# A change to a kernel

A Trainium2 kernel in raw Bass. Each change is traced through the code before it is run; then its result is given, and at the end why.

## The inputs

The reference program's inputs, by name, type and shape:

~~~text
x: float32 [4096, 256]
adj: int32 [4096, 4096]
L0_gnn_W_self: float32 [256, 256]
L0_gnn_b_self: float32 [256]
L0_gnn_W_nb: float32 [256, 256]
L0_gnn_b_nb: float32 [256]
L0_gnn_W_comb: float32 [512, 256]
L0_gnn_b_comb: float32 [256]
L0_ffn_Wg: float32 [256, 8]
L0_ffn_bg: float32 [8]
L0_ffn_W1: float32 [8, 256, 256]
L0_ffn_b1: float32 [8, 256]
L0_ffn_W2: float32 [8, 256, 256]
L0_ffn_b2: float32 [8, 256]
~~~

## The kernel

This version passes the check below. Parts that the changes do not touch are left out, as marked.

~~~python
from contextlib import ExitStack
import concourse.bass as bass
from concourse import mybir
ALU = mybir.AluOpType
ACT = mybir.ActivationFunctionType
AX = mybir.AxisListType
F32 = mybir.dt.float32
F16 = mybir.dt.float16
F8 = mybir.dt.float8e4
BF16 = mybir.dt.bfloat16
I32 = mybir.dt.int32
U32 = mybir.dt.uint32
P = 128
Q = 32
G = P // Q
EPS = 1e-5
XS = 2.0 ** 11
def gnn_moe_kernel(nc, x, adj, W_self, b_self, W_nb, b_nb, W_comb, b_comb, Wg, bg, W1, b1, W2, b2, out):
    N, D = x.shape
    E, _, H = W1.shape
    NT = N // P
    B = 4
    NG = NT // B
    KT = D // P
    NQ = N // G
    TT = 2 * P
    CAP = N // 2 + TT
    EH = (N + E * (TT - 1)) // TT
    ET = 2 * EH
    DUM = EH - N // TT
    PART = E * CAP + DUM * TT
    RW = 2 * D + 4
    assert D == H == 2 * P and N % (G * P) == 0 and E == 8 and B == 4
    xs_dram = nc.dram_tensor("dispatched", (2 * PART, RW), F16, kind="Internal").ap()
    yp_dram = nc.dram_tensor("pair_out", (2 * N, D), F32, kind="Internal").ap()
# ... lines 36 to 40 left out
    with ExitStack() as ctx:
        def sb(name, shape, dt):
            return ctx.enter_context(nc.sbuf_tensor(name, shape, dt))
        def sem(name):
            return ctx.enter_context(nc.semaphore(name))
        bank = [ctx.enter_context(nc.psum_tensor(f"bank{i}", [P, 512], F32)) for i in range(8)]
# ... lines 47 to 133 left out
        NQT = N // 2 // TT
# ... lines 135 to 145 left out
        def cut_setup(n):
            cuts[0] += n
            assert cuts[0] <= 2 * E * KT * H
            return setup_mem[:, cuts[0] - n:cuts[0]]
# ... lines 150 to 159 left out
        def cut(n):
            cuts[1] += n
            assert cuts[1] <= 8 * NQ
            return ring[:, cuts[1] - n:cuts[1]]
        R = 4
# ... lines 165 to 172 left out
        Y = len(yin)
# ... lines 174 to 191 left out
        s_adj = [sem(f"adj_loaded{i}") for i in range(4)]
        s_mD, s_mA, s_T, s_mm = sem("mask_by_vector"), sem("mask_by_scalar"), sem("mask_transposed"), sem("neighbours_summed")
        s_dg, s_ts, s_x1, s_s2, s_ve2, s_rs2 = (sem(n) for n in (
            "degree_chain", "acc_read", "x1_made", "stats2_chain", "variance2", "rstd2"))
        s_xh2, s_hi2, s_lo2, s_tp2, s_xT2, s_lgp = (sem(n) for n in (
            "normalised2", "hi2", "lo2", "transposed2", "transposed2_copied", "logits_product"))
        s_lg = sem("logits")
# ... lines 199 to 214 left out
            def __init__(self, eng, s, base):
                self.eng, self.s, self.base, self.n = eng, s, base, 0
            def __call__(self, ins):
                self.n += 1
                ins.then_inc(self.s, 1)
                self.eng.wait_ge(self.s, self.base + self.n)
        def flat(a, t):
            return a[:, at(t), :].rearrange("p o n -> p (o n)")
        def spread(a, n=B):
            return a[:, :].rearrange("p (o e) -> p o e", o=1).to_broadcast((P, n, E))
        def at(t, n=1):
            return slice(t, t + n) if isinstance(t, int) else bass.ds(t, n)
        def div(t, u, known, lag, n):
            return (known - lag) // n if known is not None else (unroll[0] // n) * kreg[0] + (u - lag) // n
        kreg, unroll = [None], [B]
        AGG, EVAC, X1, NORM, LOGIT, SCORE, HOT, SLOT = 3, 4, 5, 6, 7, 8, 11, 13
        PA, PZ, PT, PL, PR = 1, 2, 4, 5, 10
        EMAX, ESCALE, ESPLIT, PM = 2, 3, 4, 1
        GATE_STEPS = NT + SLOT - B + 1
        def steps(eng, step, peel, end, total=None, tail=0):
            run(eng, step, None, end)
        def run(eng, step, loops, end, n=B, done=0):
            for t in range(done, end):
                step(t, t, t)
        LAST_RANKS, EARLY_PE, EARLY_DVE = NT + PR - B, 2, 1
        TAB1 = 7
        def live(known, lag, total=None):
            total = NT if total is None else total
            return known is None or 0 <= known - lag < total
        def write_pad(eng, h, e):
            row = eng.value_load(padrow[0:1, h, e:e + 1], min_val=0, max_val=2 * PART - TT)
            eng.dma_start(xs_dram[bass.ds(row, TT), :].rearrange("(p s) n -> p s n", s=2),
                          pad[:, :, :].to_broadcast((P, 2, RW))).then_inc(s_padw[h], 16)
        HI_DVE, LO_DVE = 24, 24
        def z_row(t):
            return z_hi[:, at(t), 0:D].rearrange("p o d -> p (o d)")
        def hi_made(eng, t):
            if t < HI_DVE:
                eng.wait_ge(s_hiA, t + 1)
            else:
                eng.wait_ge(s_hiD, t - HI_DVE + 1)
        def lo_made(eng, t):
            if t < LO_DVE:
                eng.wait_ge(s_loP, t + 1)
            else:
                eng.wait_ge(s_loD, t - LO_DVE + 1)
        def load_experts(eng, held, lags, t, u, known):
            kept = {j: r for j, r in held.get("tiles", {}).items() if u > 0}
            held["tiles"] = {}
            for lag in lags:
                if live(known, lag, ET):
                    held[lag] = kept.get(u - lag)
                    if held[lag] is None:
                        held[lag] = eng.value_load(tab[0:1, 1, at(t - lag)], min_val=0, max_val=E - 1)
                    kept[u - lag] = held[lag]
            held["tiles"] = {j: r for j, r in kept.items() if j > u - max(lags)}
        XCUT = (0, 1, 2, 4, 6, NG)
        def load_x(eng, i, quadrants):
            a, b = XCUT[i:i + 2]
            for g in quadrants:
                eng.dma_start(x_sb[Q * g:Q * g + Q, B * a:B * b, :].rearrange("p (k e) d -> p k (e d)", e=B),
                              x_v[g, a:b].rearrange("k c n -> c k n")).then_inc(s_x[i], 16)
        def apart(eng):
            eng.nop(nofuse=True)
        block = ctx.enter_context(nc.Block())
        @block.sync
        def _(sp):
            for i in range(len(XCUT) - 1):
                load_x(sp, i, (0, 1))
            def load_adj(t):
                s = 2 * (t % 2)
                if t >= 2:
                    sp.wait_ge(s_mD, t - 1)
                for g in range(G):
                    sp.dma_start(stage[Q * g:Q * g + Q, s], adj_v[t // B, t % B, g, :, 0:2, :]).then_inc(s_adj[s], 16)
            def load_expert(k):
                if k:
                    sp.wait_ge(s_el, 2 * k)
                for w, m in enumerate((W1, W2)):
                    sp.dma_start(wst[:, w], m[k].rearrange("(t p) n -> p t n", p=P)).then_inc(s_ew, 16)
            def write_dummy(i):
                q = i // DUM * PART + E * CAP + i % DUM * TT
                sp.dma_start(xs_dram[q:q + TT, :].rearrange("(p s) n -> p s n", s=2),
                             pad[:, :, :].to_broadcast((P, 2, RW))).then_inc(s_dum, 16)
            for t in range(NT):
                if t == 2:
                    for w, b_ in enumerate((b_self, b_nb)):
                        sp.dma_start(bcol[:, w, :], b_.rearrange("(t p) -> p t", p=P), allow_slow_non_contiguous=True).then_inc(s_small, 16)
                    sp.dma_start(wg_f[:, :, :], Wg.rearrange("(t p) n -> p t n", p=P)).then_inc(s_small, 16)
                    sp.dma_start(const_bc[:, :], b_comb.rearrange("(o n) -> o n", o=1).to_broadcast((P, D))).then_inc(s_small, 16)
                    sp.dma_start(bg_bc[:, :], bg.rearrange("(o n) -> o n", o=1).to_broadcast((P, E))).then_inc(s_small, 16)
                    load_expert(0)
                    sp.wait_ge(s_pad, 2)
                if t >= 7 and t % B == 3:
                    load_expert((t - 3) // B)
                load_adj(t)
                if 4 <= t < 4 + 2 * DUM:
                    write_dummy(t - 4)
            sp.wait_ge(s_tab, 2)
            for e in range(E):
                write_pad(sp, 0, e)
            sp.wait_ge(s_dum, 32 * DUM)
            sp.wait_ge(s_mA, NT)
            sp.wait_ge(s_mD, NT)
            def part_written(h):
                sp.wait_ge(s_padw[h], 16 * E)
                sp.wait_ge(s_sc[h], 16 * NT)
            def load_rows(t, u, known):
                if known == 0:
                    part_written(0)
                if known == EH:
                    part_written(1)
                a = u % R
                if known is None or known >= R:
                    sp.wait_ge(s_etp, t - R + 1)
                    sp.wait_ge(s_idc, t - R + 1)
                    apart(sp)
                row = sp.value_load(tab[0:1, 0, at(t)], min_val=0, max_val=2 * PART - TT)
                sp.dma_start(erow[:, a], xs_dram[bass.ds(row, TT), :].rearrange("(p s) n -> p s n", s=2)).then_inc(s_er[a], 16)
                if known == R - 1:
                    sp.wait_ge(s_mm, NT)
                    sp.dma_start(b2_bc[:, :, :].rearrange("p e n -> p (e n)"),
                                 b2.rearrange("(o e) n -> o (e n)", o=1).to_broadcast((P, E * H))).then_inc(s_b2, 16)
                if known in PADS:
                    if known == PADS[0]:
                        sp.wait_ge(s_tab, 4)
                    write_pad(sp, 1, PADS.index(known))
                if known in PAIRS:
                    load_pairs(PAIRS.index(known))
            PADS = range(7, 7 + E)
            PAIRS = range(EH + 7, EH + 7 + 2 * Y, 2)
            def load_pairs(k):
                first = k < NG // 2
                if k in (0, NG // 2):
                    for a in range(R):
                        sp.wait_ge(s_ysc[a], 32 * -(-((EH if first else ET) - a) // R))
                if not first:
                    sp.wait_ge(s_o2, B * (k - Y + 1))
                sp.dma_start(yin[k % Y].rearrange("p e k n -> p (e k n)"), yp_v[k]).then_inc(s_yl[k % Y], 16)
            run(sp, load_rows, ((4, 5), (6, 7)), ET)
            for k in range(NG // 2, NG):
                load_pairs(k)
            for k in range(NG // 2, NG):
                sp.wait_ge(s_o2, NT // 2 + (B - 1) * (k - NG // 2 + 1))
                sp.wait_ge(s_pa, 2 * (k - NG // 2 + 1))
                for g in range(G):
                    sp.dma_start(out_v[g, k], x_sb[Q * g:Q * g + Q, B * k:B * k + B, :].rearrange("p e d -> p (e d)")).then_inc(s_out, 16)
            sp.wait_ge(s_out, 16 * G * NG)
        @block.gpsimd
        def _(pool):
            gp = nc.gpsimd
            gp.iota(diff[:, :], [[1, P]], base=0, channel_multiplier=-1).then_inc(s_io, 1)
            gp.memset(mhalf[:, :], -0.5).then_inc(s_io, 1)
            small = dict(channel_multiplier=0, allow_small_or_imprecise_dtypes=True)
            gp.iota(iota8[:, :], [[1, E]], base=0, **small).then_inc(s_io, 1)
            gp.iota(region[:, :, :], [[PART, 2], [0, NG // 2], [CAP, E]], base=0, **small).then_inc(s_io, 1)
            gp.iota(q256[:, :], [[TT, N // 2 // TT]], base=0, **small).then_inc(s_iot, 1)
            gp.iota(tio[:, :], [[1, EH]], base=0, **small).then_inc(s_iot, 1)
            gp.iota(tior[:, :, :], [[PART, 2], [TT, EH]], base=0, **small).then_inc(s_iot, 1)
            gp.iota(row32[:, :, D:D + 1], [[2 * B * P, NG], [2, B], [0, 1]], base=0, channel_multiplier=2 * B).then_inc(s_io, 1)
            pool.wait_ge(s_io, 5)
            gp.memset(pad[:, :, :], 0.0).then_inc(s_pad, 1)
            pool.wait_ge(s_pad, 1)
            gp.iota(pad32[:, D:D + 1], [[0, 1]], base=2 * N, channel_multiplier=1).then_inc(s_pad, 1)
            pool.wait_ge(s_pad, 2)
            for g in range(G):
                if g:
                    pool.wait_ge(s_gi, g)
                gp.iota(gidx[Q * g:Q * g + Q, :], [[0, 1]], base=g, channel_multiplier=4 * B).then_inc(s_gi, 1)
            pool.wait_ge(s_gi, G)
            def rstd(k):
                pool.wait_ge(s_ve, k + 1)
                gp.tensor_tensor(rs[:, at(B * k, B)], ve[:, at(B * k, B)], mhalf[:, :], ALU.pow).then_inc(s_rs, 1)
                pool.wait_ge(s_rs, k + 1)
                gp.tensor_tensor(nbx[:, at(B * k, B)], mean[:, at(B * k, B)], rs[:, at(B * k, B)], ALU.mult).then_inc(s_nb, 1)
            def gather(t):
                s = 2 * (t % 2) + 1
                if t >= 2:
                    pool.wait_ge(s_mA, t - 1)
                for b in (2, 3):
                    gp.indirect_dma_start(
                        out=stage[:, s, b - 2, :], out_offset=None, in_=adj_q[:, :],
                        in_offset=bass.IndirectOffsetOnAxis(ap=gidx[:, 0:1], axis=0),
                        element_offset=(b * NQ + t // B * P + t % B) * N).then_inc(s_adj[s], 16)
            def dispatch(t):
                pool.wait_ge(s_lo2, t + 1)
                pool.wait_ge(s_hi2, t + 1)
                pool.wait_ge(s_slot, t // B + 1)
                for c in range(2):
                    gp.indirect_dma_start(
                        out=xs_dram[:, :], out_offset=bass.IndirectOffsetOnAxis(ap=slot[:, t, c:c + 1], axis=0),
                        in_=rows_f[:, t, :].bitcast(F16), in_offset=None).then_inc(s_sc[t // (NT // 2)], 16)
            def lo(t):
                hi_made(pool, t)
                apart(pool)
                gp.tensor_tensor(flat(z_lo, t), xh[:, t % 4, :], z_row(t), ALU.subtract).then_inc(s_loP, 1)
            rstd(0)
            rstd(1)
            for t in range(LO_DVE):
                if t % B == 0 and t // B + 2 < NG:
                    rstd(t // B + 2)
                lo(t)
                if t in (5, 13):
                    gather(t // 8)
            pool.dma_start(b1c[:, :, :], b1.rearrange("e (t p) -> p e t", p=P), allow_slow_non_contiguous=True).then_inc(s_b12, 16)
            pool.wait_ge(s_pad, 2)
            sent = 0
            for s in range(GATE_STEPS + 1):
                if 0 <= s - X1 < NT:
                    t = s - X1
                    pool.wait_ge(s_ve2, t + 1)
                    gp.tensor_tensor(rs[:, t:t + 1], ve[:, t:t + 1], mhalf[:, 0:1], ALU.pow).then_inc(s_rs2, 1)
                if s + 2 < NT:
                    gather(s + 2)
                for _ in range(1 if s < NT - 2 else 2):
                    if sent < B * ((s - SLOT) // B + 1):
                        dispatch(sent)
                        sent += 1
            def scatter(t, u, known):
                a = u % R
                pool.wait_ge(s_idc, t + 1)
                pool.wait_ge(s_ey, t + 1)
                apart(pool)
                for s in range(2):
                    gp.indirect_dma_start(
                        out=yp_dram[:, :], out_offset=bass.IndirectOffsetOnAxis(ap=enum[:, a, s:s + 1], axis=0),
                        in_=ysb[:, a, s, :], in_offset=None, bounds_check=2 * N - 1, oob_is_err=False).then_inc(s_ysc[a], 16)
            steps(pool, scatter, 1, ET, ET)
            for k in range(NG // 2, NG):
                for c in range(2):
                    pool.wait_ge(s_ps, 2 * (k - NG // 2) + c + 1)
                    if c:
                        pool.wait_ge(s_pa, 2 * (k - NG // 2) + 1)
                    gp.tensor_tensor(x_sb[:, B * k + B - 1, :], x_sb[:, B * k + B - 1, :], yin[k % Y][:, B - 1, c, :], ALU.add).then_inc(s_pa, 1)
        @block.scalar
        def _(act):
            sc = nc.scalar
            for i in range(len(XCUT) - 1):
                load_x(act, i, (2, 3))
            for w, m in enumerate((W_self, W_nb)):
                act.dma_start(wraw[:, w], m.rearrange("(t p) n -> p t n", p=P)).then_inc(s_w, 16)
            act.dma_start(wraw[:, 2:4].rearrange("p w t n -> p (w t) n"),
                          W_comb.rearrange("(t p) n -> p t n", p=P)).then_inc(s_w, 16)
            act.wait_ge(s_cst, 1)
            sc.activation(unused[:, :], m100[:, :], ACT.Sigmoid)
            def masks(t, u, known):
                s = 2 * (u % 2) + 1
                act.wait_ge(s_adj[s], 32 * (div(t, u, known, 0, 2) + 1))
                if known is None or known >= 2:
                    act.wait_ge(s_T, t - 1)
                apart(act)
                sc.activation(mask[:, u % 2, 2:4, :], stage[:, s], ACT.Sigmoid, bias=m100[:, 0:1], scale=200.0,
                              saturate=False).then_inc(s_mA, 1)
            for t in range(NT):
                if t >= 4:
                    lo_made(act, t - 4)
                if t % B == 0:
                    act.wait_ge(s_nb, t // B + 1)
                sc.activation(xh[:, t % 4, :], flat(x_sb, t), ACT.Identity, bias=nbx[:, at(t)],
                              scale=rs[:, at(t)]).then_inc(s_xh, 1)
                if 0 < t <= HI_DVE:
                    act.wait_ge(s_xh, t)
                    sc.copy(z_row(t - 1), xh[:, (t - 1) % 4, :]).then_inc(s_hiA, 1)
            masks(0, 0, 0)
            for w in range(2):
                act.wait_ge(s_wtp, w + 1)
                sc.copy(wT[:, w].rearrange("p t n -> p (t n)"), wps[w][:, :]).then_inc(s_wtc, 1)
            masks(1, 1, 1)
            act.wait_ge(s_scw, 1)
            for w in range(KT):
                sc.activation(wf[:, 0, w, :], fold[w][:, :], ACT.Copy, scale=scw[:, 0:1]).then_inc(s_wfh, 1)
            def main_step(t, u, known):
                if live(known, AGG):
                    j, r = t - AGG, (u - AGG) % 4
                    act.wait_ge(s_dg, 2 * j + 2)
                    sc.activation(row16[:, at(j), 0:D].rearrange("p o d -> p (o d)"), acc[r % 2][:, 0:D], ACT.Copy, scale=rdeg[:, r:r + 1]).then_inc(s_agh, 1)
                if live(known, EVAC):
                    act.wait_ge(s_atp, t - EVAC + 1)
                    if known is None or known - EVAC >= 1:
                        act.wait_ge(s_zp, t - EVAC)
                    apart(act)
                    sc.copy(aT[:, :], etp16[0]).then_inc(s_aev, 1)
                if live(known, LOGIT):
                    act.wait_ge(s_tp2, t - LOGIT + 1)
                    if known is None or known - LOGIT >= 1:
                        act.wait_ge(s_lgp, t - LOGIT)
                    apart(act)
                    sc.copy(xT[:, :], tp2[:, :]).then_inc(s_xT2, 1)
                if live(known, NORM):
                    act.wait_ge(s_xh2, t - NORM + 1)
                    apart(act)
                    sc.copy(row16[:, at(t - NORM), 0:D].rearrange("p o d -> p (o d)"), xh[:, (u - NORM) % 2, :]).then_inc(s_hi2, 1)
                if live(known, 0) and known not in (0, 1):
                    masks(t, u, known)
                if u % B == ESPLIT % B and live(known, ESPLIT):
                    expert_hi(div(t, u, known, ESPLIT, B))
            def expert_hi(k):
                act.wait_ge(s_es, k + 1)
                for w in range(2):
                    sc.activation(w12[:, at(k), w, 0].rearrange("p o t n -> p (o t n)"), wst[:, w].rearrange("p t n -> p (t n)"),
                                  ACT.Copy, scale=s12[:, w:w + 1]).then_inc(s_eh, 1)
            act.wait_ge(s_cp, 1)
            steps(act, main_step, 3, NT + LOGIT, tail=1)
            act.wait_ge(s_wd, 1)
            sc.activation(wexp[:, :], wdif[:, :], ACT.Exp).then_inc(s_wx, 1)
            sc.activation(unused[:, :], m100[:, :], ACT.Gelu)
            def expert_step(t, u, known):
                if known == TAB1:
                    act.wait_ge(s_tab, 4)
                ex = act.value_load(tab[0:1, 1, at(t)], min_val=0, max_val=E - 1)
                if known is None or known >= 2:
                    act.wait_ge(s_elo, t - 1)
                for h in range(KT):
                    act.wait_ge(s_ehp, 2 * t + h + 1)
                    sc.activation(ehid[:, u % 2, h, :], hps[2 * (u % 2) + h][:, 0:TT], ACT.Gelu,
                                  bias=b1c[:, bass.ds(ex, 1), h], scale=sc1[:, bass.ds(ex, 1)]).then_inc(s_eg, 1)
                act.wait_ge(s_eg, 2 * t + 2)
                if known is None or known >= 2:
                    act.wait_ge(s_eyp, t - 1)
                sc.activation(ehl[:, u % 2, 0].rearrange("p t n -> p (t n)"), ehid[:, u % 2].rearrange("p t n -> p (t n)"),
                              ACT.Copy, scale=shs[:, bass.ds(ex, 1)]).then_inc(s_ehi, 1)
            act.wait_ge(s_tab, 2)
            act.wait_ge(s_b12, 16)
            steps(act, expert_step, 2, ET, ET)
            for k in range(NG // 2):
                act.wait_ge(s_o2, B * k + B)
                for g in range(G):
                    act.dma_start(out_v[g, k], x_sb[Q * g:Q * g + Q, B * k:B * k + B, :].rearrange("p e d -> p (e d)")).then_inc(s_out, 16)
            act.wait_ge(s_wm, 1)
            for k in range(NG // 2, NG):
                act.wait_ge(s_yl[k % Y], 16 * (k // Y + 1))
                for c in range(2):
                    sc.activation(yin[k % Y][:, B - 1, c, :], yin[k % Y][:, B - 1, c, :], ACT.Copy,
                                  scale=wts[:, c, B * k + B - 1:B * k + B]).then_inc(s_ps, 1)
        @block.vector
        def _(dve):
            v = nc.vector
            def stats_a(k):
                for e in range(B):
                    v.bn_stats(st6[:, e, :], flat(x_sb, B * k + e)).then_inc(s_st, 1)
                dve.wait_ge(s_st, 2 * B * k + B)
                for e in range(B):
                    if e == 0:
                        apart(dve)
                    v.bn_aggr(mv[:, e, :], st6[:, e, :]).then_inc(s_st, 1)
                dve.wait_ge(s_st, 2 * B * (k + 1))
                v.tensor_scalar(mean[:, at(B * k, B)], mv[:, :, 0], -1.0, None, ALU.mult)
                v.tensor_scalar(ve[:, at(B * k, B)], mv[:, :, 1],
                                EPS, XS ** -2, ALU.add, ALU.mult).then_inc(s_ve, 1)
            def powers(ch, out_, inv, mx):
                ch(v.tensor_scalar(mx, mx, 1e-30, None, ALU.max))
                ch(v.tensor_scalar(out_.bitcast(U32), mx.bitcast(U32), 0x7F800000, None, ALU.bitwise_and))
                ch(v.reciprocal(inv, out_))
            dve.wait_ge(s_io, 5)
            v.tensor_scalar(identf[:, :], diff[:, :], 0.0, None, ALU.is_equal).then_inc(s_idt, 1)
            v.tensor_scalar(ident[:, :], diff[:, :], 0.0, None, ALU.is_equal).then_inc(s_idt, 1)
            v.tensor_scalar(upper[:, :], diff[:, :], 0.0, None, ALU.is_gt).then_inc(s_idt, 1)
            v.memset(ones[:, :], 1.0).then_inc(s_idt, 1)
            v.memset(m100[:, :], -100.0).then_inc(s_cst, 1)
            v.memset(onesE[:, :], 1.0).then_inc(s_cst, 1)
            v.memset(z_hi[:, :, D:D + 1], 1.0).then_inc(s_cst, 1)
            v.memset(base[:, :, :], 0.0)
            v.memset(carry[:, :], 1.0).then_inc(s_cst, 1)
# ... lines 578 to 584 left out
            def masks(t, u, known):
                s = 2 * (u % 2)
                if known is None or known >= 2:
                    dve.wait_ge(s_T, t - 1)
                dve.wait_ge(s_adj[s], 64 * (div(t, u, known, 0, 2) + 1))
                apart(dve)
                v.tensor_scalar(mask[:, u % 2, 0:2, :], stage[:, s], 0.0, None, ALU.is_gt, saturate=False).then_inc(s_mD, 1)
            def mask_transpose(t, u, known):
                dve.wait_ge(s_mD, t + 1)
                dve.wait_ge(s_mA, t + 1)
                if known is None or known >= 4:
                    dve.wait_ge(s_mm, t - 3)
                v.transpose(maskT32[u % 4], mask32[u % 2]).then_inc(s_T, 1)
            for t in range(HI_DVE, NT):
# ... lines 599 to 634 left out
            def main_step(t, u, known):
# ... lines 636 to 642 left out
                if live(known, AGG):
                    g_, p, q = t - AGG, acc[(u - AGG) % 2], (u - AGG) % 4
                    dve.wait_ge(s_mm, g_ + 1)
                    v.tensor_scalar(sdeg[:, q:q + 1], p[:, D:D + 1], 1.0, None, ALU.max).then_inc(s_dg, 1)
                    dve.wait_ge(s_dg, 2 * g_ + 1)
# ... lines 648 to 663 left out
                if live(known, X1):
# ... lines 665 to 671 left out
                    v.tensor_scalar(ve[:, at(j)], mv2[:, r, 1:2], EPS, XS ** -2, ALU.add, ALU.mult).then_inc(s_ve2, 1)
                if live(known, 0) and known not in (0, 1):
                    masks(t, u, known)
                    mask_transpose(t, u, known)
                if u % B == EMAX % B and live(known, EMAX):
                    expert_max(div(t, u, known, EMAX, B))
                if u % B == ESCALE % B and live(known, ESCALE):
                    expert_scales(div(t, u, known, ESCALE, B))
                if u % B == ESPLIT % B and live(known, ESPLIT):
                    expert_lo(div(t, u, known, ESPLIT, B))
                if live(known, SCORE):
                    i = t - SCORE
                    dve.wait_ge(s_lgp, i + 1)
                    v.scalar_tensor_tensor(lg[:, (u - SCORE) % B, :], lbank[(u - SCORE) % 2][:, 0:E], scw[:, 3:4], bg_bc[:, :],
                                           ALU.mult, ALU.add).then_inc(s_lg, 1)
                if u % B == HOT % B and live(known, HOT):
                    choose(div(t, u, known, HOT, B))
                if u % B == SLOT % B and live(known, SLOT):
                    slots(div(t, u, known, SLOT, B))
                if known in (NT - 3, NT - 2, NT - 1):
                    table(0, known - NT + 3)
            def expert_max(k):
                dve.wait_ge(s_ew, 32 * (k + 1))
                dve.wait_ge(s_b12, 16)
                for w in range(2):
                    v.tensor_reduce(emx[:, w:w + 1], wst[:, w].rearrange("p t n -> p (t n)"), AX.X, ALU.max, apply_absolute_value=True)
                v.tensor_reduce(emx[:, 2:3], flat(b1c, k), AX.X, ALU.max, apply_absolute_value=True).then_inc(s_emx, 1)
            def expert_scales(k):
                dve.wait_ge(s_emr, k + 1)
                ch = Chain(dve, s_ech, 5 * k)
                v.tensor_copy(ecl[:, 0:2], emr[:, 0:2])
                ch(v.tensor_copy(ecl[:, 2:3], emr[:, 2:3]))
                ch(v.scalar_tensor_tensor(ecl[:, 2:3], emr[:, 0:1], float(D), ecl[:, 2:3], ALU.mult, ALU.add))
                powers(ch, ep2[:, :], ein[:, :], ecl[:, :])
                v.tensor_scalar(sc1[:, at(k)], ep2[:, 0:1], 2.0 ** -14 / XS, None, ALU.mult)
                v.tensor_scalar(shs[:, at(k)], ein[:, 2:3], 2.0 ** 14, None, ALU.mult)
                v.scalar_tensor_tensor(sc2[:, at(k)], ep2[:, 2:3], 2.0 ** -28, ep2[:, 1:2], ALU.mult, ALU.mult)
                v.tensor_scalar(s12[:, :], ein[:, 0:2], 2.0 ** 14, None, ALU.mult).then_inc(s_es, 1)
            def expert_lo(k):
                dve.wait_ge(s_eh, 2 * k + 2)
                for w in range(2):
                    v.scalar_tensor_tensor(w12[:, at(k), w, 1].rearrange("p o t n -> p (o t n)"),
                                           wst[:, w].rearrange("p t n -> p (t n)"), s12[:, w:w + 1],
                                           w12[:, at(k), w, 0].rearrange("p o t n -> p (o t n)"),
                                           ALU.mult, ALU.subtract).then_inc(s_el, 1)
# ... lines 717 to 740 left out
            HN = 6 + B - 1
            def slots(k):
                dve.wait_ge(s_rkp, k + 1)
                ch = Chain(dve, s_sl, 3 * k)
                ch(v.tensor_tensor(rk[:, :, :], rbank[:, 0:B * E].rearrange("p (b e) -> p b e", b=B),
                                   region[:, at(k), :].to_broadcast((P, B, E)), ALU.add))
                v.tensor_copy(cntt[:, at(k), :].rearrange("p o e -> p (o e)"), tbank)
                for c in range(2):
                    last = v.tensor_tensor(pick[:, c], hot[:, c], rk[:, :, :], ALU.mult)
                ch(last)
                ch(v.tensor_reduce(slotf[:, :, :], pick[:, :, :, :], AX.X, ALU.add))
                v.tensor_copy(slot[:, at(B * k, B), :].rearrange("p t c -> p c t"), slotf[:, :, :]).then_inc(s_slot, 1)
            TCH = (0, 3, 6)
            def table(h, part):
                ch = Chain(dve, s_tch, TCH[part] + 7 * h)
                count, mine = cntt[:, NG // 2 * (h + 1) - 1, :], slice(EH * h, EH * h + EH)
                if part == 0:
                    dve.wait_ge(s_iot, 3)
                    ch(v.tensor_tensor(cmpq[:, :, :], count.rearrange("p (e o) -> p e o", o=1).to_broadcast((P, E, NQT)),
                                       q256[:, :].rearrange("p (o q) -> p o q", o=1).to_broadcast((P, E, NQT)), ALU.is_gt))
                    ch(v.tensor_reduce(nti[:, :], cmpq[:, :, :], AX.X, ALU.add))
                    v.tensor_scalar(coef[:, :], nti[:, :], -float(TT), float(CAP), ALU.mult, ALU.add)
                    ch(v.tensor_tensor_scan(cinc[:, :], onesE[:, :], nti[:, :], 0.0, ALU.mult, ALU.add))
                if part == 1:
                    ch(v.tensor_tensor(tge[:, :, :], tio[:, :].rearrange("p (t o) -> p t o", o=1).to_broadcast((P, EH, E)),
                                       spread(cinc, EH), ALU.is_ge))
                    ch(v.tensor_reduce(texp[:, mine], tge[:, :, :], AX.X, ALU.add))
                    ch(v.tensor_tensor(tge[:, :, :], tge[:, :, :], spread(coef, EH), ALU.mult))
                if part == 2:
                    ch(v.tensor_reduce(tjmp[:, :], tge[:, :, :], AX.X, ALU.add))
                    v.tensor_tensor(tab[:, 0, mine], tior[:, h, :], tjmp[:, :], ALU.add)
                    v.tensor_scalar(tab[:, 1, mine], texp[:, mine], float(E - 1), None, ALU.min)
                    v.tensor_tensor(padrow[:, h, :], count, region[:, NG // 2 * h, :], ALU.add).then_inc(s_tab, 2)
            steps(dve, main_step, 4, NT + HOT - B + 1, tail=1)
            v.tensor_tensor(wdif[:, :], m12[:, :, 1], m12[:, :, 0], ALU.subtract).then_inc(s_wd, 1)
            def mix_weights():
                dve.wait_ge(s_wx, 1)
                ch = Chain(dve, s_wc, 0)
                ch(v.tensor_scalar(wden[:, :], wexp[:, :], 1.0, None, ALU.add))
                ch(v.reciprocal(wts[:, 0, :], wden[:, :]))
                v.tensor_tensor(wts[:, 1, :], wexp[:, :], wts[:, 0, :], ALU.mult).then_inc(s_wm, 1)
            expert_of = {}
            def expert_step(t, u, known):
                if known == TAB1:
                    dve.wait_ge(s_tab, 4)
                load_experts(dve, expert_of, (1, 3), t, u, known)
                if live(known, 0, ET):
                    dve.wait_ge(s_etp, t + 1)
                    if known is None or known >= 2:
                        dve.wait_ge(s_ehp, 2 * t - 2)
                    v.tensor_copy(exT[:, u % 2, :], etp16[u % 2]).then_inc(s_exT, 1)
                if live(known, 3, ET):
                    j, a, ex = t - 3, (u - 3) % R, expert_of[3]
                    if known == 3:
                        dve.wait_ge(s_b2, 16)
                    dve.wait_ge(s_eyp, j + 1)
                    if known is None or known - 3 >= R:
                        dve.wait_ge(s_ysc[a], 32 * div(t, u, known, 3, R))
                    v.scalar_tensor_tensor(ysb[:, a, :, :], fold[(u - 3) % 2][:, :].rearrange("p (s n) -> p s n", s=2),
                                           sc2[:, bass.ds(ex, 1)], b2_bc[:, bass.ds(ex, 1), :].to_broadcast((P, 2, H)),
                                           ALU.mult, ALU.add).then_inc(s_ey, 1)
                if live(known, 1, ET):
                    j, r, ex = t - 1, (u - 1) % 2, expert_of[1]
                    dve.wait_ge(s_ehi, j + 1)
                    v.scalar_tensor_tensor(ehl[:, r, 1].rearrange("p t n -> p (t n)"), ehid[:, r].rearrange("p t n -> p (t n)"),
                                           shs[:, bass.ds(ex, 1)], ehl[:, r, 0].rearrange("p t n -> p (t n)"),
                                           ALU.mult, ALU.subtract).then_inc(s_elo, 1)
                    a = (u - 1) % R
                    if known is None or known - 1 >= R:
                        dve.wait_ge(s_ysc[a], 32 * div(t, u, known, 1, R))
                    v.scalar_tensor_tensor(enum[:, a, :], erow32[:, a, :, D + 1], texp[:, at(j)], erow32[:, a, :, D],
                                           ALU.not_equal, ALU.add).then_inc(s_idc, 1)
                if known == 2:
                    mix_weights()
                if known in (3, 4, 5):
                    table(1, known - 3)
                if known in range(COMBINE, COMBINE + NT // 2):
                    combine(known - COMBINE, 1, known - COMBINE)
            COMBINE = EH + 8
            def combine(t, n, before):
                k = t // B
                dve.wait_ge(s_yl[k % Y], 16 * (k // Y + 1))
                for c, done in ((0, s_o1), (1, s_o2)):
                    for i in range(t, t + n):
                        if c:
                            dve.wait_ge(s_o1, before + i - t + 1)
                        v.scalar_tensor_tensor(flat(x_sb, i), yin[k % Y][:, i % B, c, :], wts[:, c, at(i)], flat(x_sb, i),
                                               ALU.mult, ALU.add).then_inc(done, 1)
            for t in range(EARLY_DVE):
                expert_step(t, t, t)
            for t in range(NT + HOT - B + 1, GATE_STEPS):
                main_step(t, t, t)
            run(dve, expert_step, ((2, COMBINE // B),), ET + 3, done=EARLY_DVE)
            for k in range(NG // 2):
                combine(NT // 2 + B * k, B - 1, NT // 2 + (B - 1) * k)
        @block.tensor
        def _(pe):
            mm = nc.tensor.matmul
            PARTS = ((0, 0), (1, 0), (0, 1))
            pe.wait_ge(s_idt, 1)
            pe.wait_ge(s_w, 48)
            for w in range(2):
                for kt in range(KT):
                    for dt in range(KT):
                        last = nc.tensor.transpose(wps[w][:, kt * D + dt * P:kt * D + dt * P + P],
                                                   wraw[:, w, dt, kt * P:kt * P + P], identf[:, :])
                last.then_inc(s_wtp, 1)
            pe.wait_ge(s_wtc, 2)
            for dt in range(KT):
                for w in range(2):
                    for kt in range(KT):
                        last = mm(fold[dt][:, w * D:w * D + D], wT[:, w, kt, dt * P:dt * P + P], wraw[:, 2 + w, kt, :],
                                  start=(kt == 0), stop=(kt == KT - 1))
                last.then_inc(s_fold, 1)
            pe.wait_ge(s_bb, 2 * KT)
            for w in range(2):
                for kt in range(KT):
                    last = mm(cbank[:, 0:D], bbig[:, w, kt, :], wraw[:, 2 + w, kt, :],
                              start=(w + kt == 0), stop=(w + kt == KT))
            last.then_inc(s_cp, 1)
            pe.wait_ge(s_idt, 4)
            pe.wait_ge(s_fmx, 3)
            mm(fms, ones[:, :], fmx[:, 0:3], start=True, stop=True).then_inc(s_fmr, 1)
            def neighbours(u, half, first):
                n = NT // 2
                for i in range(n * half, n * half + n):
                    if first:
                        lo_made(pe, i)
                    a = maskT8[u % 4][:, i // B, :, i % B]
                    mm(acc[u % 2][:, 0:D + 1], a, z_hi[:, i, :], start=(i == 0), stop=False)
                    last = mm(acc[u % 2][:, 0:D], a, z_lo[:, i, :], start=False, stop=(i == NT - 1))
                return last
            def product(out_, lhs, w, first, final):
                n = 0
                for xp, wp in PARTS:
                    for kt in range(KT):
                        last = mm(out_, lhs(xp * KT + kt), w(wp, kt), start=(first and n == 0), stop=(final and n == 3 * KT - 1))
                        n += 1
                return last
            def main_step(t, u, known):
                if live(known, 0):
                    pe.wait_ge(s_T, t + 1)
                    if known is None or known >= 2:
                        pe.wait_ge(s_agl, t - 1)
                    apart(pe)
                    neighbours(u, 0, known == 0)
                if u % B == PM and live(known, PM):
                    k = div(t, u, known, PM, B)
                    pe.wait_ge(s_emx, k + 1)
                    if known is None or known - PM >= 3 * B:
                        pe.wait_ge(s_slot, k - 2)
                    mm(emr, ones[:, :], emx[:, 0:3], start=True, stop=True).then_inc(s_emr, 1)
                if live(known, PZ):
                    j = t - PZ
                    if known == PZ:
                        pe.wait_ge(s_wf, KT + 2)
                    pe.wait_ge(s_aev, j + 1)
                    if known is None or known - PZ >= 1:
                        pe.wait_ge(s_ts, j)
                    product(zb, lambda q: aT[:, (2 * KT + q) * P:(2 * KT + q) * P + P], lambda wp, kt: wf[:, wp, kt, 0:D], True, False)
                    product(zb, lambda q: aT[:, q * P:q * P + P], lambda wp, kt: wf[:, wp, kt, D:2 * D], False, True).then_inc(s_zp, 1)
                if live(known, 0):
                    neighbours(u, 1, known == 0).then_inc(s_mm, 1)
                if live(known, PA):
                    j = t - PA
                    pe.wait_ge(s_agl, j + 1)
                    if known is None or known - PA >= 1:
                        pe.wait_ge(s_aev, j)
                    apart(pe)
                    for q in range(2 * KT):
                        nc.tensor.transpose(etp16[0][:, q * P:q * P + P], row16[:, at(j), q * P:q * P + P].rearrange("p o d -> p (o d)"), ident[:, :])
                    for q in range(2 * KT):
                        z = (z_hi, z_lo)[q // KT][:, at(j), q % KT * P:q % KT * P + P].rearrange("p o d -> p (o d)")
                        last = nc.tensor.transpose(etp16[0][:, (2 * KT + q) * P:(2 * KT + q) * P + P], z, ident[:, :])
                    last.then_inc(s_atp, 1)
                if live(known, PT):
                    j = t - PT
                    pe.wait_ge(s_lo2, j + 1)
                    if known is None or known - PT >= 1:
                        pe.wait_ge(s_xT2, j)
                    apart(pe)
                    for q in range(2 * KT):
                        last = nc.tensor.transpose(tp2[:, q * P:q * P + P],
                                                   row16[:, at(j), q * P:q * P + P].rearrange("p o d -> p (o d)"), ident[:, :])
                    last.then_inc(s_tp2, 1)
                if live(known, PL):
                    j = t - PL
                    pe.wait_ge(s_xT2, j + 1)
                    if known is None or known - PL >= 2:
                        pe.wait_ge(s_lg, j - 1)
                    product(lbank[(u - PL) % 2][:, 0:E], lambda q: xT[:, q * P:q * P + P], lambda wp, kt: wg_s[:, wp, kt, :],
                            True, True).then_inc(s_lgp, 1)
                if u % B == PR % B and live(known, PR):
                    k = div(t, u, known, PR, B)
                    pe.wait_ge(s_both, k + 1)
                    pe.wait_ge(s_es, k + 3 if known is None else min(k + 3, E))
                    mm(rbank[:, 0:B * E], upper[:, :], both[:, :, :].rearrange("p b e -> p (b e)"), start=True, stop=False)
                    mm(rbank[:, 0:B * E], ones[:, :], base[:, 0:B, :].rearrange("p b e -> p (b e)"), start=False, stop=True)
                    mm(tbank, ones[:, :], base[:, B, :], start=True, stop=True).then_inc(s_rkp, 1)
            pe.wait_ge(s_idt, 2)
            pe.wait_ge(s_cst, 6)
            steps(pe, main_step, 3, LAST_RANKS)
            expert_of = {}
            def expert_step(t, u, known):
                if known == TAB1:
                    pe.wait_ge(s_tab, 4)
                if known == 1:
                    pe.wait_ge(s_lg, NT - 1)
                if known == EARLY_PE:
                    pe.wait_ge(s_slot, NG)
                load_experts(pe, expert_of, (1, 2), t, u, known)
                if live(known, 0, ET):
                    a = u % R
                    pe.wait_ge(s_er[a], 16 * (div(t, u, known, 0, R) + 1))
                    for q in range(2 * KT):
                        for s in range(2):
                            last = nc.tensor.transpose(etp16[u % 2][:, q * TT + s * P:q * TT + s * P + P],
                                                       erow[:, a, s, q * P:q * P + P], ident[:, :])
                    last.then_inc(s_etp, 1)
                if live(known, 1, ET):
                    j, r = t - 1, (u - 1) % 2
                    pe.wait_ge(s_exT, j + 1)
                    ex = expert_of[1]
                    for h in range(KT):
                        n = 0
                        for xp, wp in PARTS:
                            for kt in range(KT):
                                w = w12[:, bass.ds(ex, 1), 0, wp, kt, h * P:h * P + P].rearrange("p o n -> p (o n)")
                                last = mm(hps[2 * r + h][:, 0:TT], w, exT[:, r, (xp * KT + kt) * TT:(xp * KT + kt + 1) * TT],
                                          start=(n == 0), stop=(n == 3 * KT - 1))
                                n += 1
                        last.then_inc(s_ehp, 1)
                if live(known, 2, ET):
                    j, r = t - 2, (u - 2) % 2
                    ex = expert_of[2]
                    pe.wait_ge(s_elo, j + 1)
                    if known is None or known - 2 >= 2:
                        pe.wait_ge(s_ey, j - 1)
                    for s in range(2):
                        n = 0
                        for xp, wp in PARTS:
                            for kt in range(KT):
                                w = w12[:, bass.ds(ex, 1), 1, wp, kt, :].rearrange("p o n -> p (o n)")
                                last = mm(fold[r][:, s * H:s * H + H], ehl[:, r, xp, kt, s * P:s * P + P], w,
                                          start=(n == 0), stop=(n == 3 * KT - 1))
                                n += 1
                    last.then_inc(s_eyp, 1)
            pe.wait_ge(s_tab, 2)
            pe.wait_ge(s_el, 2 * E)
            for t in range(EARLY_PE):
                expert_step(t, t, t)
            main_step(LAST_RANKS, LAST_RANKS, LAST_RANKS)
            run(pe, expert_step, ((1, 5),), ET + 2, 2 * B, done=EARLY_PE)
_INS = ['x', 'adj', 'L0_gnn_W_self', 'L0_gnn_b_self', 'L0_gnn_W_nb', 'L0_gnn_b_nb', 'L0_gnn_W_comb', 'L0_gnn_b_comb',
        'L0_ffn_Wg', 'L0_ffn_bg', 'L0_ffn_W1', 'L0_ffn_b1', 'L0_ffn_W2', 'L0_ffn_b2']
def kernel(**inputs):
    import numpy as _np
    import concourse.bacc as _bacc
    from concourse import mybir as _mybir
    from concourse.bass_utils import run_bass_kernel_spmd as _run
    nc = _bacc.Bacc("TRN2", target_bir_lowering=False, num_devices=1)
    arrays, args = {}, []
    for name in _INS:
        a = _np.ascontiguousarray(inputs[name])
        arrays[f"in_{name}_dram"] = a
        args.append(nc.dram_tensor(f"in_{name}_dram", a.shape, _mybir.dt.from_np(a.dtype), kind="ExternalInput").ap())
    args.append(nc.dram_tensor("out_0_dram", inputs['x'].shape, _mybir.dt.float32, kind="ExternalOutput").ap())
    gnn_moe_kernel(nc, *args)
    r = _run(nc, [arrays], core_ids=[0])
    return r.results[0]["out_0_dram"]
~~~

## The check

Each version is built for the chip and then run in the instruction-level simulator with its race detector on. The run must end, and the outputs must be finite and agree with the reference within bounds. A version can fail by a data race, a semaphore race, a deadlock, NaN or inf, wrong values, a read of memory that it has not written, or a refusal by the build. The simulator fills memory that was never written with NaN and refuses most reads of bytes that still belong to an earlier tile.

## Change 1, to the kernel above

~~~diff
--- before.py
+++ after.py
@@ -424,6 +424,8 @@
                     t = s - X1
                     pool.wait_ge(s_ve2, t + 1)
                     gp.tensor_tensor(rs[:, t:t + 1], ve[:, t:t + 1], mhalf[:, 0:1], ALU.pow).then_inc(s_rs2, 1)
+                if s >= PL and s < NT:
+                    pool.wait_ge(s_lgp, s - PL + 1)
                 if s + 2 < NT:
                     gather(s + 2)
                 for _ in range(1 if s < NT - 2 else 2):
@@ -890,6 +892,8 @@
                     if known is None or known - PM >= 3 * B:
                         pe.wait_ge(s_slot, k - 2)
                     mm(emr, ones[:, :], emx[:, 0:3], start=True, stop=True).then_inc(s_emr, 1)
+                if live(known, 0):
+                    neighbours(u, 1, known == 0).then_inc(s_mm, 1)
                 if live(known, PZ):
                     j = t - PZ
                     if known == PZ:
@@ -899,8 +903,6 @@
                         pe.wait_ge(s_ts, j)
                     product(zb, lambda q: aT[:, (2 * KT + q) * P:(2 * KT + q) * P + P], lambda wp, kt: wf[:, wp, kt, 0:D], True, False)
                     product(zb, lambda q: aT[:, q * P:q * P + P], lambda wp, kt: wf[:, wp, kt, D:2 * D], False, True).then_inc(s_zp, 1)
-                if live(known, 0):
-                    neighbours(u, 1, known == 0).then_inc(s_mm, 1)
                 if live(known, PA):
                     j = t - PA
                     pe.wait_ge(s_agl, j + 1)
~~~

### Trace

1. The diff.
 - Hunk 1 (gpsimd gate loop): for `PL <= s < NT`, `pool.wait_ge(s_lgp, s - PL + 1)` is added, with PL = 5. It sits after the `rs` power for `s - X1` and before `gather(s + 2)` and `dispatch`. It touches only semaphore `s_lgp`.
 - Hunks 2 and 3 (tensor `main_step`): `neighbours(u, 1, known == 0).then_inc(s_mm, 1)` moves from after the two `zb` products to before them. It touches `acc[u % 2]`, `maskT8[u % 4]`, `z_hi`, `z_lo`, `s_mm`.

2. The moved block, taken first. Does it lose a wait? The `acc[u % 2]` reuse guard `pe.wait_ge(s_agl, t - 1)` and `pe.wait_ge(s_T, t + 1)` stand at the head of the step, before both halves. On trip 0, `lo_made(pe, i)` travels inside `neighbours`. The second half now follows `emr` or the first half; the `zb` products kept their waits `s_aev` and `s_ts`. Matmuls complete in program order, as the Trainium skill's TensorE page says, so `s_mm` = t + 1 still means that both halves landed.

3. Could the earlier `s_mm` starve anything? At t = 2 the order is half 0, half 1, then PZ for j = 0 with `s_aev >= 1`. Half 1 needs nothing from PZ, and `s_mm` only comes sooner. The count stays one per trip. Whether `acc` and `zb` share a bank is in lines left out; `zb` opened between the two halves of an `acc` group before and now opens after the group closes, which is no looser.

4. Now the new wait. Who raises `s_lgp`? Only the PL block on PE: `j = t - PL`, ending in `.then_inc(s_lgp, 1)`. So `s_lgp >= s - 4` is met by PE trip t = s. In that trip the printed order is: half 0, PM, half 1, PZ, PA, PT, PL. PE must therefore pass every wait up to PL in trip s.

5. Is the mask supply enough for PE trip s? `s_T >= s + 1` needs `gather(s)`, issued at Pool step s - 2, before the blocked point. For s = 5, gathers 0 to 6 are already out (0 and 1 in the `lo` loop, 2 to 6 at steps 0 to 4). This part is satisfied.

6. Is `s_xT2 >= j + 1` reachable? For PE trip 5, j = 0; ACT copies it at its step 7 (LOGIT = 7), ahead of `masks(7)` in that step. `gather(7)` is the one held back, and it is not needed for the copy. This path closes too.

7. PT lies before PL in the same PE trip. At trip 5, `j = t - PT` = 1 and the line is `pe.wait_ge(s_lo2, j + 1)`, so `s_lo2 >= 2` is needed before PL for j = 0 can issue. Row tile 1 must have been normalised and split.

8. What does tile 1 need? ACT makes its hi half at step 7: `act.wait_ge(s_xh2, t - NORM + 1)` = 2. The normalised value uses the second variance's reciprocal root, signalled by `s_rs2`. The consumer of `s_rs2` is in the part of DVE's `main_step` left out; by name and stage constants (X1 = 5, NORM = 6), the normalisation of tile j follows `rs[:, j]`.

9. Who raises `s_rs2`? Only Pool: `if 0 <= s - X1 < NT: t = s - X1`. Pool step 5 handles tile 0, giving `s_rs2` = 1. Tile 1 belongs to Pool step 6. At step 5, Pool now halts on `s_lgp >= 1`.

10. The loop by hand at s = 5: Pool (step 5) waits `s_lgp >= 1`; PE (trip 5) waits `s_lo2 >= 2` in PT; DVE and ACT need `s_rs2 >= 2` for tile 1; Pool raises it only at step 6. No other instruction raises either semaphore. The cycle closes. On PE's queue PL cannot overtake PT, since a blocked wait stops what follows it.

11. Is it only a first-trip effect? At a middle trip, s = 16: `s_lgp >= 12` needs `s_lo2 >= 13` (j = 12), which needs `s_rs2 >= 13`, raised at Pool step 17. The offset is one step everywhere, so no timing escapes it. The last value, s = NT - 1, has the same offset but is never reached.

12. Weighing: the reordered `neighbours` stays ordered by the head-of-step waits. The added Pool wait is short by one stage, because PT of the next tile precedes PL on PE and depends on Pool's next `rs`. The stop is certain on every schedule, given that the unseen normalisation waits for `s_rs2`. The forecast is a deadlock at Pool step 5.

Verdict before the run: it deadlocks (chance of passing: 4 in 100).

### Result

The version deadlocked.

~~~text
DeadlockException: Deadlock detected!
simulate(): machine quiescent with 13 timeline(s) still parked — deadlock:
  Core 0: ACT waits for DVE, DVE waits for PL, PL waits for PE, PE waits for ACT.
  Core 0: ACT is stuck at I-2670 (Activation, kernel.py:492): degree_chain (Sem149) is 8 and must be >= 10. DVE I-5160 (TensorScalarPtr, kernel.py:648) would add 1, but comes 1 instruction after I-5158, where DVE is stuck; 55 more instructions would add to it.
  Core 0: DVE is stuck at I-5158 (TensorScalarPtr, kernel.py:643): rstd2 (Sem154) is 1 and must be >= 2. PL I-1500 (TensorTensor, kernel.py:426) would add 1, but comes 5 instructions after I-1492, where PL is stuck; 30 more instructions would add to it.
~~~

## Trying a fix

Steps 7 to 10 found it: DVE's `rstd2` is 1 and must be >= 2, and PL's power at kernel.py:426 comes 5 instructions after PL's halt at I-1492. A repair can wait on the product one PE trip earlier, keeping the hold before `gather` and the moved `neighbours`.

~~~diff
--- before.py
+++ after.py
@@ -425,6 +425,6 @@
                     pool.wait_ge(s_ve2, t + 1)
                     gp.tensor_tensor(rs[:, t:t + 1], ve[:, t:t + 1], mhalf[:, 0:1], ALU.pow).then_inc(s_rs2, 1)
-                if s >= PL and s < NT:
-                    pool.wait_ge(s_lgp, s - PL + 1)
+                if s > PL and s < NT:
+                    pool.wait_ge(s_lgp, s - PL)
                 if s + 2 < NT:
                     gather(s + 2)
~~~

At Pool step s the wait now needs PE trip s - 1, whose PT needs tile s - 5; Pool raises that tile's `s_rs2` just above the wait. Masks up to s + 1 are already gathered, which covers DVE and ACT step s + 1. The risk is a left-out `s_lo2` line that sits a step later than the stage constants suggest, or a later race from the earlier `s_mm`. Both look unlikely. Chance of passing: 88 in 100.

The patched version passed the check.

The run confirms that with the wait asking for one product fewer at each Pool step the stop is gone, and that the moved `neighbours` passes with it; the patched version was not run on a chip. The patch cures the fault: `rs` for tile s - 5 is raised before the wait that needs it. It gives up one trip of the intended hold before `gather`. The forecast's doubt about `s_lo2` rested on left-out lines.

## Why change 1 failed

The rule comes from the code: each queue stops at its unmet wait, so an engine must not wait for a count whose own needs lie behind that wait. Before the change, nothing in Pool's gate loop waited directly for `s_lgp`, so the power for tile 1 was not held behind PE's logits product for tile 0. The unrepaired waits would hang a chip too (not run): none of these semaphores has another source.

The trace in hindsight. The forecast was right. Steps 8 and 9 decided it: `s_rs2` is 1 and the 2 lies one Pool step beyond the halt, as the message confirms. Step 6 is false: "This path closes too". The copy at ACT step 7 stands behind AGG, which with j = 4 needs `s_dg >= 10` and had 8.

Step 10 says "PE (trip 5) waits `s_lo2 >= 2` in PT"; the message has PE waiting for ACT, likely at the earlier PZ with j = 3, `s_aev >= 4`, while ACT steps 4 to 6 gave 3. Steps 7, 8 and 10 rested on left-out lines for who raises `s_lo2` and who waits for `s_rs2`; the message settles only the second. "Short by one stage" in step 12 holds: the patched version loosens the wait by one and passes.

To carry over. When a wait is added to one engine of a software pipeline, write down which step of every other engine must finish for that count, including every earlier wait in the same step, and check that none needs something the waiting engine issues afterwards.
